# A change to a kernel

A Trainium2 kernel in raw Bass. Each change is traced through the code before it is run; then its result is given, and at the end why.

## The inputs

From the reference program:

~~~python
kernel_name = 'mk_xattn_seq_d4_seqx_r8_2e4dce'
~~~

The reference program's inputs, by name, type and shape:

~~~text
x: float32 [4, 256, 256]
ctx_2048: float32 [4, 256, 256]
mask_BxS2_bf1: bool [4, 256]
L0_xattn_ln1_w: float32 [256]
L0_xattn_ln1_b: float32 [256]
L0_xattn_ln2_w: float32 [256]
L0_xattn_ln2_b: float32 [256]
L0_xattn_maa_x: float32 [256]
L0_xattn_maa_w1: float32 [256, 160]
L0_xattn_maa_w2: float32 [5, 32, 256]
L0_xattn_maa_stack: float32 [5, 256]
L0_xattn_time_decay: float32 [256]
L0_xattn_decay_w1: float32 [256, 64]
L0_xattn_decay_w2: float32 [64, 256]
L0_xattn_faaaa: float32 [32, 8]
L0_xattn_Wr: float32 [256, 256]
L0_xattn_Wk: float32 [256, 256]
L0_xattn_Wv: float32 [256, 256]
L0_xattn_Wg: float32 [256, 256]
L0_xattn_Wo: float32 [256, 256]
L0_xattn_gn_w: float32 [256]
L0_xattn_gn_b: float32 [256]
L0_xattn_ffn_maa_k: float32 [256]
L0_xattn_ffn_maa_r: float32 [256]
L0_xattn_ffn_Wk: float32 [256, 256]
L0_xattn_ffn_Wr: float32 [256, 256]
L0_xattn_ffn_Wv: float32 [256, 256]
L1_xattn_Wq: float32 [256, 256]
L1_xattn_Wk: float32 [256, 256]
L1_xattn_Wv: float32 [256, 256]
L1_xattn_Wo: float32 [256, 256]
L1_xattn_ln_gamma: float32 [256]
L1_xattn_ln_beta: float32 [256]
L1_xattn_gate: float32 [1]
L2_xattn_ln1_w: float32 [256]
L2_xattn_ln1_b: float32 [256]
L2_xattn_ln2_w: float32 [256]
L2_xattn_ln2_b: float32 [256]
L2_xattn_maa_x: float32 [256]
L2_xattn_maa_w1: float32 [256, 160]
L2_xattn_maa_w2: float32 [5, 32, 256]
L2_xattn_maa_stack: float32 [5, 256]
L2_xattn_time_decay: float32 [256]
L2_xattn_decay_w1: float32 [256, 64]
L2_xattn_decay_w2: float32 [64, 256]
L2_xattn_faaaa: float32 [32, 8]
L2_xattn_Wr: float32 [256, 256]
L2_xattn_Wk: float32 [256, 256]
L2_xattn_Wv: float32 [256, 256]
L2_xattn_Wg: float32 [256, 256]
L2_xattn_Wo: float32 [256, 256]
L2_xattn_gn_w: float32 [256]
L2_xattn_gn_b: float32 [256]
L2_xattn_ffn_maa_k: float32 [256]
L2_xattn_ffn_maa_r: float32 [256]
L2_xattn_ffn_Wk: float32 [256, 256]
L2_xattn_ffn_Wr: float32 [256, 256]
L2_xattn_ffn_Wv: float32 [256, 256]
L3_xattn_ln1_scale: float32 [256]
L3_xattn_ln1_offset: float32 [256]
L3_xattn_wq1: float32 [256, 2048]
L3_xattn_bq1: float32 [2048]
L3_xattn_wk1: float32 [256, 2048]
L3_xattn_bk1: float32 [2048]
L3_xattn_wv1: float32 [256, 2048]
L3_xattn_bv1: float32 [2048]
L3_xattn_wo1: float32 [2048, 256]
L3_xattn_bo1: float32 [256]
L3_xattn_bias_k1: float32 [1, 1, 16, 128]
L3_xattn_bias_v1: float32 [1, 1, 16, 128]
L3_xattn_ln2_scale: float32 [256]
L3_xattn_ln2_offset: float32 [256]
L3_xattn_wq2: float32 [256, 2048]
L3_xattn_bq2: float32 [2048]
L3_xattn_wk2: float32 [256, 2048]
L3_xattn_bk2: float32 [2048]
L3_xattn_wv2: float32 [256, 2048]
L3_xattn_bv2: float32 [2048]
L3_xattn_wo2: float32 [2048, 256]
L3_xattn_bo2: float32 [256]
L3_xattn_bias_k2: float32 [1, 1, 16, 128]
L3_xattn_bias_v2: float32 [1, 1, 16, 128]
L3_xattn_ln_mlp_scale: float32 [256]
L3_xattn_ln_mlp_offset: float32 [256]
L3_xattn_w_fc1: float32 [256, 1024]
L3_xattn_b_fc1: float32 [1024]
L3_xattn_w_fc2: float32 [1024, 256]
L3_xattn_b_fc2: float32 [256]
~~~

## The kernel

This version passes the check below. Parts that the changes do not touch are left out, as marked.

~~~python
from contextlib import ExitStack
import concourse.bass as bass
from concourse import mybir
F32 = mybir.dt.float32
F32R = mybir.dt.float32r
U8 = mybir.dt.uint8
ALU = mybir.AluOpType
ACT = mybir.ActivationFunctionType
AX_X = mybir.AxisListType.X
P = 128
B, T, E = 4, 256, 256
NTOK = B * T
C = E // P
TILES = NTOK // P
HALF = 512
S = 8
EPS = 1e-5
H1, D1 = 16, 16
HPC = P // D1
H3, D3 = 16, 128
KEYS = T + 2
F3 = 1024
FT = F3 // P
W1, W2, DW1, DW2 = 0, 2 * 256, 2 * 256 + 5 * 256, 2 * 256 + 5 * 256 + 2 * 128
WK, WV, WR, WG, WO, FK, FR, FV = (DW2 + 256 + 512 * i for i in range(8))
NW = FV + 512
LN1W, LN1B, LN2W, LN2B, MAAX, STACK, TD, GNW, GNB, FMK, FMR = 0, 2, 4, 6, 8, 10, 20, 22, 24, 26, 28
UCOL = 30
NV = UCOL + S
G1, B1, GATE, LN3, BFC1 = 0, 2, 4, 5, 17
BQ, BK, BIASK = (BFC1 + FT + 32 * i for i in range(3))
HMASK = BIASK + 32
NVA = HMASK + HPC
MOST_NEGATIVE = -3.0e38
MIX = [1, 0, 2, 3, 4]
POOL_K = 3
def build_program(nc, x_in, ctx_in, mask_in, prev_in, s0_in, const_in, wrk_in, vec_in, veca_in,
                  w1l_in, w3_in, wv_in, rows_in, bv_in, biasv_in, fc1_in, fc2_in, out):
    with ExitStack() as stack:
        def sem(name):
            return stack.enter_context(nc.semaphore(name))
        def sb(name, shape, dt=F32, where=stack):
            return where.enter_context(nc.sbuf_tensor(name, shape, dt))
        X = sb("X", [P, TILES, E])
        XNT = sb("XNT", [P, TILES, E])
        STAT = sb("STAT", [P, TILES, 6])
        MV = sb("MV", [P, TILES, 2])
        VE = sb("VE", [P, 3, TILES])
        CONST = sb("CONST", [P, 3, P])
        IDENT, CENTER, MEAN8 = CONST[:, 0, :], CONST[:, 1, :], CONST[:, 2, :]
        EPSC = sb("EPSC", [P, 1])
        VEC = sb("VEC", [P, 2, NV])
        VECA = sb("VECA", [P, NVA])
        PREV = sb("PREV", [P, 2, TILES])
# ... lines 55 to 62 left out
        CF = sb("CF", [P, T])
        with ExitStack() as scope:
            AR = sb("AR", [P, 14 * 2048 + 2056], F32, scope)
            WRK = sb("WRK", [P, NW], F32, scope)
        with ExitStack() as scope:
# ... lines 68 to 72 left out
            MASKB = sb("MASKB", [P, B * T], F32, scope)
            P1R = sb("P1R", [P, 4 * 2 * T], F32, scope)
            PT1 = sb("PT1", [P, 2, 2, T], F32, scope)
            VM = sb("VM", [P, 2, TILES, P], F32, scope)
            ZV = sb("ZV", [P, TILES, D1], F32, scope)
# ... lines 78 to 80 left out
            RI1 = sb("RI1", [P, 2, 2], F32, scope)
            GT = sb("GT", [P, 1], F32, scope)
            CARRY = sb("CARRY", [P, 1], F32, scope)
        P1 = P1R[:, :].rearrange("p (n k t) -> p n k t", n=4, k=2)
        XT1 = P1R[:, :].rearrange("p (c t) -> p c t", c=C)
        AOT = XT1
        with ExitStack() as scope:
            HF = sb("HF", [P, C, NTOK], F32, scope)
            Hh = sb("Hh", [P, C, NTOK], F32R, scope)
            Hl = sb("Hl", [P, C, NTOK], F32R, scope)
            WQK = sb("WQK", [P, 2, E], F32, scope)
# ... lines 92 to 106 left out
            HB = sb("HB", [P, 2, 3], F32, scope)
            BV = sb("BV", [P, 2 * D3], F32, scope)
# ... lines 109 to 117 left out
            PB = sb("PB", [P, TILES, 32], F32, scope)
            PBT = sb("PBT", [32, NTOK], F32, scope)
            BVD = sb("BVD", [P, H3, 32], F32, scope)
            WAUX = sb("WAUX", [32, E], F32, scope)
        WOALL = KV1[:, :, :].rearrange("p k (h e) -> p (k h) e", e=E)
# ... lines 123 to 127 left out
        def slot(i, n=1):
            return AR[:, i * 2048:(i + n) * 2048]
        def fm(i):
            return slot(i).rearrange("p (a t) -> p a t", a=8)
        XN = AR[:, 14 * 2048:14 * 2048 + 2056].rearrange("p (a t) -> p a t", a=8)
        SX = fm(1)
        X5 = [fm(2), fm(3), fm(4)]
        KT, VT, RT, WT = (fm(i) for i in (5, 6, 7, 8))
        KS, VS, RS, WS = (fm(i) for i in (9, 10, 11, 12))
        M1 = slot(11).rearrange("p (m t) -> p m t", m=2)
        DT = slot(13)[:, 0:NTOK]
        TH = fm(0)
        G2 = fm(13)
        RK, T1 = fm(4), fm(1)
        AK = [fm(2), fm(3)]
        MK = [fm(8), fm(0)]
        SS = [AR[:, 5 * 2048 + 2056 * i:5 * 2048 + 2056 * (i + 1)].rearrange("p (d t) -> p d t", d=S)
              for i in (0, 1)]
        AS, ATT, SQ, SD, YT = (fm(i) for i in (4, 9, 10, 11, 12))
        XK, XR, KK, KK2, RR, FT1 = (fm(i) for i in (2, 3, 4, 5, 6, 7))
        CRAW = slot(9).rearrange("p (m d) -> p m d", m=TILES)
        AT = fm(12)
        banks = [stack.enter_context(nc.psum_tensor(f"bank{i}", [P, 512], F32)) for i in range(8)]
# ... lines 151 to 175 left out
        xt_ready, q1_proj, q1_hi, q1_lo, km_hi, km_lo, vm_clear, vm_ready = (
            sem(n) for n in ("xt_ready", "q1_proj", "q1_hi", "q1_lo", "km_hi", "km_lo", "vm_clear", "vm_ready"))
        sc_ready, sc_masked, sc_max, p1_ready, p1_inv, p1_scaled, p1_turned, pt_out, pv_done = (
            sem(n) for n in ("sc_ready", "sc_masked", "sc_max", "p1_ready", "p1_inv", "p1_scaled", "p1_turned",
                             "pt_out", "pv_done"))
        ao_turned, out1_ready = sem("ao_turned"), sem("out1_ready")
# ... lines 182 to 201 left out
        def lnw(li, col, c):
            return VEC[:, li, col + c:col + c + 1]
# ... lines 204 to 217 left out
        def ln_act(act, n):
            act.wait_ge(ln_var, n + 1)
            nc.scalar.activation(VE[:, 1, :], VE[:, 0, :], ACT.Sqrt).then_inc(ln_root, 1)
        def turn(pe, src, c, hf):
            for k in range(4):
                last = nc.tensor.transpose(banks[2 * c + hf][:, k * P:(k + 1) * P],
                                           src[:, 4 * hf + k, c * P:(c + 1) * P], IDENT)
            last.then_inc(turned, 1)
        def ln_turn(pe, n):
            for hf in range(2):
                pe.wait_ge(ln_rows, TILES * n + 4 * hf + 4)
                for c in range(C):
                    turn(pe, XNT, c, hf)
        TURN_ORDER = [(c, hf) for hf in range(2) for c in range(C)]
        def g_par(j):
            return j % 2
        PRODUCT_BANKS = (3, 5, 6, 7)
        PROJ = [[("v", 1), ("qk", 4)], [("v", 2), ("qk", 5)], [("v", 3), ("qk", 6)], [("qk", 7)], [("qk", 8)],
                [("qk", 9)], [("qk", 10)], [("v", 4), ("qk", 11)]]
        PROLOGUE = [("qk", 0), ("qk", 1), ("v", 0), ("qk", 2), ("qk", 3)]
        def slots(case):
            return [[x for x in PROJ[s] if case != "last" or s < 4]
                    + ([("o", s - 3)] if case != "first" or s >= 3 else []) for s in range(8)]
        def flat(case):
            return [x for y in slots(case) for x in y]
        def earlier(line):
            step = {"qk": 8, "v": 4, "o": 8}
            return [(k, n - step[k]) for k, n in line]
        def products(case, s):
# ... lines 247 to 249 left out
            elif case == "end":
                at, before = len(PROLOGUE + flat("first") + flat("last")), flat("last")[-4:]
                line = todo = [("o", 5), ("o", 6), ("o", 7)]
            else:
                at = len(PROLOGUE) + (0 if case == "first" else len(flat("first")))
                before = PROLOGUE[-4:] if case == "first" else earlier(flat("steady")[-4:])
                line, todo = flat(case), slots(case)[s]
                k = sum(len(y) for y in slots(case)[:s])
                return [(*x, PRODUCT_BANKS[(at + k + m) % 4], (before + line)[k + m]) for m, x in enumerate(todo)]
            return [(*x, PRODUCT_BANKS[(at + m) % 4], (before + line)[m]) for m, x in enumerate(todo)]
        def wait_taken(eng, I, product):
            if product is not None:
                kind, n = product
                if kind == "qk":
                    eng.wait_ge(qk_lo, 8 * I + n + 1)
                elif kind == "v":
                    eng.wait_ge(v_added, 4 * I + n + 1)
                else:
                    eng.wait_ge(o_added, 8 * I + n + 1)
        def attention_pairs(eng, a, pair):
            pair(8 * a, "first")
            with eng.Fori(8 * a + 1, 8 * a + 7) as i:
                pair(i, "steady")
            pair(8 * a + 7, "last")
        def lagged(case, s, lag):
            return not (case == "first" and s < lag)
        @block.sync
        def _(sp):
# ... lines 278 to 284 left out
            def to_scan(src, dst, name):
                for b in range(B):
                    for c in range(C):
                        p0 = 32 * b + 16 * c
                        sp.dma_start(dst[p0:p0 + 16, :, :], src[:, 4 * c + b, :]).then_inc(moved[name], 16)
            def rwkv_moves(li):
                for n, (src, dst, name) in enumerate(((WT, WS, "w"), (KT, KS, "k"), (VT, VS, "v"),
                                                      (RT, RS, "r"))):
                    if name == "w":
                        sp.wait_ge(decay_e, 4 * (li + 1))
                    else:
                        sp.wait_ge(proj_out, 18 * li + 2 + 4 * (n + 1))
                    to_scan(src, dst, name)
# ... lines 298 to 307 left out
            def load_qk(H):
                sp.dma_start(WQK[:, :, :], w3_in[bass.ds(H, 1), :, 0:2, :].rearrange("o p w e -> p (o w) e")
                             ).then_inc(ld_wqk, 16)
            def load_wo(H):
                sp.dma_start(WO3[:, :], w3_in[bass.ds(H, 1), :, 2, :].rearrange("o p e -> p (o e)")).then_inc(ld_wo3, 16)
            def load_wv(I):
                sp.dma_start(WV3[:, :, :], wv_in[bass.ds(I, 1), :, :, :].rearrange("o p c e -> p (o c) e")
                             ).then_inc(ld_wv, 16)
            def load_bv(I):
                sp.dma_start(BV[:, :], bv_in[bass.ds(I, 1), :].to_broadcast([P, 2 * D3])).then_inc(ld_bv, 16)
            def load_aux(a):
                sp.dma_start(WOALL, w3_in[H3 * a:H3 * (a + 1), :, 2, :].rearrange("h p e -> p h e")).then_inc(ld_wo, 16)
                sp.dma_start(BVD[:, :, :], biasv_in[a]).then_inc(ld_aux, 16)
                sp.wait_ge(waux_out, a + 1)
                sp.dma_start(WAUX[16:17, :], rows_in[a:a + 1, :]).then_inc(ld_bo, 16)
# ... lines 323 to 372 left out
        def _(pe):
            def proj(bank, w, col, rhs, hf, m=0, stride=E):
                for c in range(C):
                    last = nc.tensor.matmul(banks[bank][:, :], w[:, col + stride * c + P * m:col + stride * c + P * m + P],
                                            rhs[:, 4 * c + 2 * hf:4 * c + 2 * hf + 2, :], start=(c == 0),
                                            stop=(c == C - 1))
                return last
            def rows(bank, w, rhs, pair):
                for k in range(2):
                    m = 2 * pair + k
                    for c in range(C):
                        last = nc.tensor.matmul(banks[bank][:, k * E:(k + 1) * E],
                                                rhs[:, 4 * c + m // 2, (m % 2) * P:(m % 2) * P + P],
                                                w[:, c * E:(c + 1) * E], start=(c == 0), stop=(c == C - 1))
                return last
# ... lines 388 to 402 left out
            def rwkv(li, n_ln, xs):
# ... lines 404 to 410 left out
                def mix(n):
                    j = MIX[n]
                    for q in range(4):
                        c, hf = q // 2, q % 2
                        if n:
                            pe.wait_ge(mix_scaled, 20 * li + 4 * n + q - 3)
                        nc.tensor.matmul(banks[q][:, :], WRK[:, W2 + 256 * j + P * c:W2 + 256 * j + P * c + P],
                                         M1[:, j // 4, hf * HALF:(hf + 1) * HALF], start=True,
                                         stop=True).then_inc(mix_ready, 1)
                def project(n, col):
                    pe.wait_ge(x5_ready, 20 * li + 4 * (n + 1))
                    for q in range(4):
                        if n == 1:
                            pe.wait_ge(decay_e, 4 * li + q + 1)
                        else:
                            pe.wait_ge(proj_out, 18 * li + 2 + 4 * (n - 1) + q + 1)
                        proj(4 + q, WRK, col, X5[n % 3], q % 2, q // 2).then_inc(proj_ready, 1)
# ... lines 428 to 444 left out
                for k in range(9):
                    for q in range(4):
                        if k == 0:
                            pe.wait_ge(bonus_ready, li + 1)
                            src = T1
                        else:
                            pe.wait_ge(read_out, 8 * li + k)
                            src = MK[(k - 1) % 2]
# ... lines 453 to 482 left out
            def unit_scores(i, j, c):
                g, h, b = 8 * i + j, 2 * i + j // 4, j % 4
                if b in (0, 2):
                    pe.wait_ge(km_lo, 2 * h + 1 + b // 2)
                if not (isinstance(i, int) and g < 2):
                    pe.wait_ge(sc_max, g - 1)
                for tt in range(2):
                    qs = slice((2 * b + tt) * P, (2 * b + tt) * P + P)
                    ks = slice(b * T, (b + 1) * T)
                    for n, (q, k) in enumerate(((Q1h, KMh), (Q1h, KMl), (Q1l, KMh))):
                        last = nc.tensor.matmul(banks[g_par(j)][:, tt * T:(tt + 1) * T], q[:, c, qs],
                                                k[:, (j // 4) % 2, ks], start=(n == 0), stop=(n == 2))
                last.then_inc(sc_ready, 1)
            def unit_turn(i, j):
                g = 8 * i + j
                pe.wait_ge(p1_scaled, g + 1)
                if not (isinstance(g, int) and g < 2):
                    pe.wait_ge(pt_out, g - 1)
                for ss in range(2):
                    for tt in range(2):
                        last = nc.tensor.transpose(banks[2 + g_par(j)][:, ss * T + tt * P:ss * T + (tt + 1) * P],
                                                   P1[:, j % 4, tt, ss * P:(ss + 1) * P], IDENT)
                last.then_inc(p1_turned, 1)
            def unit_values(i, j, c):
                g, h, b = 8 * i + j, 2 * i + j // 4, j % 4
                first = isinstance(h, int) and h % HPC == 0
                if b == 0:
                    pe.wait_ge(vm_ready, 2 * h + 2)
                pe.wait_ge(pt_out, g + 1)
                for ss in range(2):
                    last = nc.tensor.matmul(banks[4 + 2 * c + b // 2][:, (b % 2) * T:(b % 2 + 1) * T],
                                            VM[:, (j // 4) % 2, 2 * b + ss, :],
                                            PT1[:, g_par(j), ss, :], start=(first and ss == 0), stop=(ss == 1),
                                            skip_group_check=True)
                last.then_inc(pv_done, 1)
            def audio():
                pe.wait_ge(x_sum, 8)
                for c, hf in TURN_ORDER:
                    turn(pe, X, c, hf)
                pe.wait_ge(xt_ready, 4)
                for q in range(4):
                    proj(4 + q, W1L[:, 0, :, :].rearrange("p c e -> p (c e)"), 0,
                         XT1[:, :, :].rearrange("p c (b t) -> p (c b) t", b=B), q % 2, q // 2).then_inc(q1_proj, 1)
                pe.wait_ge(q1_lo, 4)
                def body(i, c):
                    c_before = 0 if isinstance(i, int) and i == 4 else c
                    for j in range(8):
                        unit_scores(i, j, c)
                        if not (isinstance(i, int) and 8 * i + j < 2):
                            unit_turn(i, j - 2)
                        if not (isinstance(i, int) and 8 * i + j < 3):
                            unit_values(i, j - 3, c_before if j < 3 else c)
                for c in range(C):
                    body(4 * c, c)
                    with pe.Fori(4 * c + 1, 4 * c + 4) as i:
                        body(i, c)
                unit_turn(8, -2)
                unit_values(8, -3, 1)
                unit_turn(8, -1)
                unit_values(8, -2, 1)
                unit_values(8, -1, 1)
                pe.wait_ge(ao_turned, 4)
                for pair in range(4):
                    rows(pair, W1L[:, 3, :, :].rearrange("p c e -> p (c e)"),
                         AOT[:, :, :].rearrange("p c (b t) -> p (c b) t", b=B), pair).then_inc(out1_ready, 1)
            context()
            rwkv(0, 1, 0)
            audio()
            rwkv(1, 3, 12)
            def three(out_, lh, ll, rh, rl, first, last):
                nc.tensor.matmul(out_, lh, rh, start=first, stop=False)
                nc.tensor.matmul(out_, lh, rl, start=False, stop=False)
                return nc.tensor.matmul(out_, ll, rh, start=False, stop=last)
            def product(I, kind, n, bank, before):
                wait_taken(pe, I, before)
                if kind == "qk":
                    pr, hf, w = (n // 4) % 2, (n // 2) % 2, n % 2
                    pe.wait_ge(wqk_lo, 2 * I + n // 4 + 1)
                    rh, rl = ((Hh, Hl), (CTh, CTl))[w]
                    for c in range(C):
                        cs, ts = slice(c * D3, (c + 1) * D3), slice(hf * HALF, (hf + 1) * HALF)
                        last = three(banks[bank][:, :], WQKh[:, pr, w, cs], WQKl[:, pr, w, cs], rh[:, c, ts],
                                     rl[:, c, ts], c == 0, c == C - 1)
                    last.then_inc(qk_full, 1)
                elif kind == "v":
                    pe.wait_ge(wv_lo, I + n // 4 + 1)
                    for k in range(2):
                        for c in range(C):
                            ts = slice((2 * (n % 4) + k) * P, (2 * (n % 4) + k + 1) * P)
                            last = three(banks[bank][:, k * 2 * D3:(k + 1) * 2 * D3], CTh[:, c, ts], CTl[:, c, ts],
                                         WVh[:, c, :], WVl[:, c, :], c == 0, c == C - 1)
                    last.then_inc(v_full, 1)
                else:
                    pr = (n // 4) % 2
                    pe.wait_ge(c3_lo, 8 * I + n + 1)
# ... lines 578 to 583 left out
            def scores3(I, s):
                par, b, G = s // 4, s % 4, 8 * I + s
                pe.wait_ge(qk_lo, 8 * I + 4 * par + 2 * (b // 2) + 2)
                pe.wait_ge(key_lo, 2 * I + par + 1)
                for tt in range(2):
                    if not (isinstance(G, int) and G < 1):
                        pe.wait_ge(p3_ready, 2 * G - 1 + tt)
                    ts = slice((2 * b + tt) * P, (2 * b + tt + 1) * P)
                    three(banks[tt][:, 0:KEYS], Q3h[:, par, ts], Q3l[:, par, ts], K3h[:, par, b, :],
                          K3l[:, par, b, :], True, True).then_inc(s3_ready, 1)
            def turn3(I, s):
                G = 8 * I + s
                pe.wait_ge(p3_scaled, 2 * G + 2)
                if not (isinstance(G, int) and G < 1):
                    pe.wait_ge(pt3_lo, G)
                for ss in range(2):
                    for tt in range(2):
                        last = nc.tensor.transpose(banks[2][:, ss * T + tt * P:ss * T + (tt + 1) * P],
                                                   P3[:, s % 2, tt, ss * P:(ss + 1) * P], IDENT)
                last.then_inc(p3_turned, 1)
            def values3(I, s):
                G, b, ds_ = 8 * I + s, s % 4, slice((s // 4 % 2) * D3, (s // 4 % 2 + 1) * D3)
                pe.wait_ge(pt3_lo, G + 1)
                pe.wait_ge(v_lo, 4 * I + (b + 1 if s >= 0 else b - 3))
                if not (isinstance(G, int) and G < 1):
                    pe.wait_ge(c3_lo, G)
                for ss in range(2):
                    m = 2 * b + ss
                    last = three(banks[4][:, 0:T], V3h[:, m, ds_], V3l[:, m, ds_],
                                 PT3h[:, s % 2, ss, :], PT3l[:, s % 2, ss, :], ss == 0, ss == 1)
                last.then_inc(c3_ready, 1)
            def pair(I, case):
# ... lines 616 to 630 left out
            def bias_products(a):
                pe.wait_ge(ld_wo, 16 * (a + 1))
                pe.wait_ge(ld_aux, 16 * (a + 1))
                for h in range(H3):
                    last = nc.tensor.matmul(banks[4][0:32, 0:E], BVD[:, h, :], WOALL[:, h, :], start=(h == 0),
                                            stop=(h == H3 - 1))
                last.then_inc(aux_ready, 1)
# ... lines 638 to 693 left out
        def _(act):
# ... lines 695 to 713 left out
            def shifted_rows(li, n_ln, n_turn, w, b, prev):
                ln_act(act, n_ln)
                nc.scalar.copy(XN[:, :, 0], PREV[:, prev, :]).then_inc(xn_ready, 1)
                for i, (c, hf) in enumerate(TURN_ORDER):
                    act.wait_ge(turned, 4 * n_turn + i + 1)
                    nc.scalar.activation(XN[:, 4 * c + 2 * hf:4 * c + 2 * hf + 2, 1:T + 1],
                                         banks[2 * c + hf][:, :].rearrange("p (b t) -> p b t", b=2), ACT.Identity,
                                         scale=lnw(li, w, c), bias=lnw(li, b, c)).then_inc(xn_ready, 1)
            def take(q, dst, func=ACT.Copy, sem_=None, **kw):
                c, hf = q // 2, q % 2
                return nc.scalar.activation(dst[:, 4 * c + 2 * hf:4 * c + 2 * hf + 2, :],
                                            banks[4 + q][:, :].rearrange("p (b t) -> p b t", b=2), func, **kw)
            def rwkv(li, n_ln, n_turn):
# ... lines 727 to 749 left out
                for k in range(S):
                    if k >= 2:
                        act.wait_ge(read_out, 8 * li + k - 1)
                    else:
                        act.wait_ge(moved["v" if k else "k"], 128 * (li + 1))
                        act.wait_ge(moved["r"], 128 * (li + 1))
                    nc.scalar.copy(SS[k % 2][:, :, 0], S0[:, S * k:S * k + S]).then_inc(state0, 1)
# ... lines 757 to 774 left out
                    sl = slice(4 * c + 2 * hf, 4 * c + 2 * hf + 2)
                    nc.scalar.activation(KK2[:, sl, :], KK[:, sl, :], ACT.Square).then_inc(fk_sq, 1)
                for pair in range(4):
                    act.wait_ge(fr_ready, 4 * li + pair + 1)
                    nc.scalar.activation(RR[:, 2 * pair:2 * pair + 2, :],
                                         banks[pair][:, :].rearrange("p (b t) -> p b t", b=2), ACT.Tanh,
                                         scale=0.5).then_inc(fr_th, 1)
            def audio():
                for i, (c, hf) in enumerate(TURN_ORDER):
                    act.wait_ge(turned, 16 + i + 1)
                    nc.scalar.copy(XT1[:, c, hf * HALF:(hf + 1) * HALF], banks[2 * c + hf][:, :]).then_inc(xt_ready, 1)
                nc.scalar.activation(GT[:, :], VECA[:, GATE:GATE + 1], ACT.Tanh).then_inc(gate_done, 1)
                for q in range(4):
                    act.wait_ge(q1_proj, q + 1)
                    nc.scalar.copy(Q1h[:, q // 2, (q % 2) * HALF:(q % 2 + 1) * HALF], banks[4 + q][:, :]).then_inc(q1_hi, 1)
                def weights(i, j):
                    g = 8 * i + j
                    act.wait_ge(sc_max, g + 1)
                    for tt in range(2):
                        last = nc.scalar.activation(P1[:, j % 4, tt, :], P1[:, j % 4, tt, :], ACT.Exp,
                                                    scale=D1 ** -0.5, bias=NS1[:, g_par(j), tt:tt + 1],
                                                    accum_out=RS1[:, g_par(j), tt:tt + 1])
                    last.then_inc(p1_ready, 1)
                def take_turned(i, j):
                    g = 8 * i + j
                    act.wait_ge(p1_turned, g + 1)
                    if not (isinstance(g, int) and g < 2):
                        act.wait_ge(pv_done, g - 1)
                    nc.scalar.copy(PT1[:, g_par(j), :, :],
                                   banks[2 + g_par(j)][:, :].rearrange("p (s t) -> p s t", s=2)).then_inc(pt_out, 1)
                def body(i):
                    for j in range(8):
                        if not (isinstance(i, int) and 8 * i + j < 2):
                            take_turned(i, j - 2)
                        weights(i, j)
                body(0)
                with act.Fori(1, 8) as i:
                    body(i)
                take_turned(8, -2)
                take_turned(8, -1)
                for q in range(4):
                    act.wait_ge(pv_done, 4 * H1 - 2 + 2 * (q % 2) if q >= 2 else 2 * H1)
                    nc.scalar.copy(AOT[:, q // 2, (q % 2) * HALF:(q % 2 + 1) * HALF],
                                   banks[4 + q][:, :]).then_inc(ao_turned, 1)
            context()
            rwkv(0, 1, 2)
            audio()
            rwkv(1, 3, 5)
            def qk_high(H, par):
                act.wait_ge(ld_wqk, 16 * (H + 1))
                nc.scalar.copy(WQKh[:, par, :, :], WQK[:, :, :]).then_inc(wqk_hi, 1)
            def wo_high(H, par):
                act.wait_ge(ld_wo3, 16 * (H + 1))
                if not (isinstance(H, int) and H < 2):
                    act.wait_ge(o_full, 4 * H - 4)
                nc.scalar.copy(WOh[:, par, :], WO3[:, :]).then_inc(wo_hi, 1)
            def wv_high(I):
                act.wait_ge(ld_wv, 16 * (I + 1))
                nc.scalar.copy(WVh[:, :, :], WV3[:, :, :]).then_inc(wv_hi, 1)
            def key_bias(H, par):
                act.wait_ge(hb_ready, H + 1)
                nc.scalar.copy(K3h[:, par, :, T:KEYS],
                               HB[:, par, 2:3].unsqueeze(2).to_broadcast([P, B, 2])).then_inc(key_hi, 1)
            def take_high(I, kind, n, bank, before):
                if kind == "qk":
                    pr, hf = (n // 4) % 2, (n // 2) % 2
                    act.wait_ge(hb_ready, 2 * I + n // 4 + 1)
                    act.wait_ge(qk_full, 8 * I + n + 1)
                    if n % 2 == 0:
                        nc.scalar.activation(Q3h[:, pr, hf * HALF:(hf + 1) * HALF], banks[bank][:, :], ACT.Identity,
                                             bias=HB[:, pr, 0:1]).then_inc(qk_hi, 1)
                    else:
                        nc.scalar.activation(K3h[:, pr, 2 * hf:2 * hf + 2, 0:T],
                                             banks[bank][:, :].rearrange("p (b t) -> p b t", b=2), ACT.Identity,
# ... lines 849 to 853 left out
            def turned_high(I, s):
                act.wait_ge(p3_turned, 8 * I + s + 1)
                nc.scalar.copy(PT3h[:, s % 2, :, :],
                               banks[2][:, :].rearrange("p (s t) -> p s t", s=2)).then_inc(pt3_hi, 1)
            def weights3(I, s):
                G = 8 * I + s
                act.wait_ge(s3_shift, G + 1)
                if not (isinstance(G, int) and G < 2):
                    act.wait_ge(p3_bias, G - 1)
                    act.wait_ge(p3_turned, G - 1)
                for tt in range(2):
                    nc.scalar.activation(P3[:, s % 2, tt, 0:T + 1], banks[tt][:, 0:T + 1], ACT.Exp,
                                         scale=D3 ** -0.5, bias=NS3[:, s % 2, tt:tt + 1],
                                         accum_out=RS3[:, s % 2, tt:tt + 1]).then_inc(p3_ready, 1)
            def context_high(I, s):
                act.wait_ge(c3_ready, 8 * I + s + 1)
                nc.scalar.copy(C3h[:, (s // 4) % 2, (s % 4) * T:(s % 4 + 1) * T], banks[4][:, 0:T]).then_inc(c3_hi, 1)
            def pair(I, case):
                final = isinstance(I, int) and I == 15
                for s in range(8):
                    todo = [x for x in products(case, s) if x[0] != "o"]
# ... lines 875 to 881 left out
                    if lagged(case, s, 2):
                        context_high(I, s - 2)
                    if s == 0 and not final:
                        qk_high(2 * I + 2, 0)
                    if s == 4 and not final:
                        qk_high(2 * I + 3, 1)
                    if s % 4 == 1:
                        wo_high(2 * I + s // 4, s // 4)
                    if s == 1:
                        key_bias(2 * I + 1, 1)
                    if s == 5 and not final:
                        key_bias(2 * I + 2, 0)
                    if s == 3 and not final:
                        wv_high(I + 1)
            for a in range(2):
# ... lines 897 to 934 left out
        def _(dve):
            def context():
                nc.vector.memset(EPSC[:, :], EPS).then_inc(eps_set, 1)
                dve.wait_ge(ld_c, 16)
                ln_dve(dve, 0, CRAW)
                for i, (c, hf) in enumerate(TURN_ORDER):
                    dve.wait_ge(ct_hi, i + 1)
                    v = slice(hf * HALF, (hf + 1) * HALF)
                    nc.vector.tensor_tensor(CTl[:, c, v], banks[2 * c + hf][:, :], CTh[:, c, v].bitcast(F32),
                                            ALU.subtract).then_inc(ct_lo, 1)
            def add_rows(sem_, n0, first_bank):
                for pair in range(4):
                    dve.wait_ge(sem_, n0 + pair + 1)
                    nc.vector.tensor_tensor(X[:, 2 * pair:2 * pair + 2, :],
                                            banks[first_bank + pair][:, :].rearrange("p (m d) -> p m d", m=2),
                                            X[:, 2 * pair:2 * pair + 2, :], ALU.add).then_inc(x_sum, 1)
            def rwkv(li, n_ln, xs):
# ... lines 952 to 991 left out
                for k in range(S):
                    if k < S - POOL_K:
# ... lines 994 to 997 left out
                        dve.wait_ge(outer_dve, (S - POOL_K) * li + k + 1)
                    else:
                        dve.wait_ge(outer_pool, POOL_K * li + k - (S - POOL_K) + 1)
                    dve.wait_ge(state0, 8 * li + k + 1)
# ... lines 1002 to 1052 left out
            def audio():
# ... lines 1054 to 1067 left out
                def values_in(h, par, c):
                    if not (isinstance(h, int) and h < 2):
                        dve.wait_ge(pv_done, 4 * h - 4)
                    else:
                        dve.wait_ge(vm_clear, 2)
                    for value, k in ((ZV[:, :, :], (h - 2) % HPC if isinstance(h, int) else h - 2 - HPC * c),
                                     (V1[:, :, bass.ds(D1 * h, D1)], h - HPC * c)):
                        nc.vector.tensor_scalar(VM[:, par, :, bass.ds(D1 * k, D1)], value, 1.0, None,
                                                ALU.mult).then_inc(vm_ready, 1)
                def keys_high(h, par, c):
                    nc.vector.tensor_scalar(KMh[:, par, :], K1[:, c, :], VECA[:, bass.ds(HMASK + h - 8 * c, 1)],
                                            None, ALU.mult).then_inc(km_hi, 1)
                def keys_low(h, par, c, hf):
                    v = slice(hf * HALF, (hf + 1) * HALF)
                    dve.wait_ge(km_hi, h + 1)
                    nc.vector.scalar_tensor_tensor(KMl[:, par, v], K1[:, c, v],
                                                   VECA[:, bass.ds(HMASK + h - 8 * c, 1)],
                                                   KMh[:, par, v].bitcast(F32), ALU.mult,
                                                   ALU.subtract).then_inc(km_lo, 1)
                def body(i, c, c_next, last=False):
                    for j in range(8):
                        g, b = 8 * i + j, j % 4
                        dve.wait_ge(sc_ready, g + 1)
                        if not (isinstance(g, int) and g < 4):
                            dve.wait_ge(p1_turned, g - 3)
                        nc.vector.memset(CARRY[:, :], 0.0)
                        for tt in range(2):
                            nc.vector.tensor_tensor_reduce(P1[:, j % 4, tt, :],
                                                           banks[g_par(j)][:, tt * T:(tt + 1) * T],
                                                           MASKB[:, b * T:(b + 1) * T], 1.0, MOST_NEGATIVE,
                                                           ALU.add, ALU.max,
                                                           NM1[:, g_par(j), tt:tt + 1]).then_inc(sc_masked, 1)
                        dve.wait_ge(sc_masked, 2 * g + 2)
                        nc.vector.tensor_scalar(NS1[:, g_par(j), :], NM1[:, g_par(j), :], -D1 ** -0.5, None,
                                                ALU.mult).then_inc(sc_max, 1)
                        if b == 0:
                            values_in(2 * i + j // 4, j // 4, c)
                        if b and not (last and j > 4):
                            h, par, c_ = 2 * i + j // 4 + 1, (j // 4 + 1) % 2, c if j < 4 else c_next
                            if b == 1:
                                keys_high(h, par, c_)
                            else:
                                keys_low(h, par, c_, b - 2)
                        dve.wait_ge(p1_ready, g + 1)
                        nc.vector.reciprocal(RI1[:, g_par(j), :], RS1[:, g_par(j), :]).then_inc(p1_inv, 1)
                keys_high(0, 0, 0)
                keys_low(0, 0, 0, 0)
                keys_low(0, 0, 0, 1)
                for c in range(C):
                    body(4 * c, c, c)
                    with dve.Fori(4 * c + 1, 4 * c + 3) as i:
                        body(i, c, c)
                    body(4 * c + 3, c, 1, c == 1)
                dve.wait_ge(gate_done, 1)
                for pair in range(4):
                    dve.wait_ge(out1_ready, pair + 1)
                    nc.vector.scalar_tensor_tensor(X[:, 2 * pair:2 * pair + 2, :],
                                                   banks[pair][:, :].rearrange("p (m d) -> p m d", m=2),
                                                   GT[:, 0:1], X[:, 2 * pair:2 * pair + 2, :], ALU.mult,
                                                   ALU.add).then_inc(x_sum, 1)
                dve.wait_ge(x_sum, 12)
            context()
            dve.wait_ge(ld_x, 16)
            dve.wait_ge(ld_small, 80)
            dve.wait_ge(turned, 8)
            rwkv(0, 1, 0)
            audio()
            rwkv(1, 3, 12)
            def take_low(I, kind, n, bank, before):
                if kind == "qk":
                    pr, hf = (n // 4) % 2, (n // 2) % 2
                    dve.wait_ge(qk_hi, 8 * I + n + 1)
                    if n % 2 == 0:
                        v = slice(hf * HALF, (hf + 1) * HALF)
                        nc.vector.scalar_tensor_tensor(Q3l[:, pr, v], banks[bank][:, :],
                                                       HB[:, pr, 0:1],
                                                       Q3h[:, pr, v].bitcast(F32), ALU.add,
                                                       ALU.subtract).then_inc(qk_lo, 1)
                    else:
                        v = slice(2 * hf, 2 * hf + 2)
                        nc.vector.scalar_tensor_tensor(K3l[:, pr, v, 0:T],
# ... lines 1149 to 1152 left out
                elif kind == "v":
                    dve.wait_ge(v_full, 4 * I + n + 1)
                    dve.wait_ge(ld_bv, 16 * (I + n // 4 + 1))
                    if not (isinstance(I, int) and 4 * I + n < 2):
                        dve.wait_ge(v_lo, 4 * I + n - 1)
                    nc.vector.tensor_tensor(V3[:, n % 2, :, :],
                                            banks[bank][:, :].rearrange("p (m d) -> p m d", m=2),
                                            BV[:, :].unsqueeze(1).to_broadcast([P, 2, 2 * D3]),
                                            ALU.add).then_inc(v_added, 1)
                else:
                    v = slice(2 * (n % 4), 2 * (n % 4) + 2)
                    dve.wait_ge(o_full, 8 * I + n + 1)
                    nc.vector.tensor_tensor(X[:, v, :], banks[bank][:, :].rearrange("p (m d) -> p m d", m=2),
                                            X[:, v, :], ALU.add).then_inc(o_added, 1)
            def row_max(I, s):
                G = 8 * I + s
                for tt in range(2):
                    dve.wait_ge(s3_ready, 2 * G + tt + 1)
                    nc.vector.tensor_reduce(NM3[:, s % 2, tt:tt + 1], banks[tt][:, 0:T + 1], AX_X,
                                            ALU.max).then_inc(s3_max, 1)
                dve.wait_ge(s3_max, 2 * G + 2)
                nc.vector.tensor_scalar(NS3[:, s % 2, :], NM3[:, s % 2, :], -D3 ** -0.5, None,
                                        ALU.mult).then_inc(s3_shift, 1)
            def turned_low(I, s):
                dve.wait_ge(pt3_hi, 8 * I + s + 1)
                nc.vector.tensor_tensor(PT3l[:, s % 2, :, :],
                                        banks[2][:, :].rearrange("p (s t) -> p s t", s=2),
                                        PT3h[:, s % 2, :, :].bitcast(F32), ALU.subtract).then_inc(pt3_lo, 1)
            def invert(I, s):
                dve.wait_ge(p3_ready, 16 * I + 2 * s + 2)
                nc.vector.reciprocal(RI3[:, s % 2, :], RS3[:, s % 2, :]).then_inc(p3_inv, 1)
            def keep_bias(I, s, a):
                b, h = s % 4, 2 * I - 16 * a + s // 4
                dve.wait_ge(p3_scaled, 16 * I + 2 * s + 2)
                nc.vector.tensor_scalar(PB[:, 2 * b:2 * b + 2, bass.ds(h, 1)], P3[:, s % 2, :, T:T + 1], 1.0,
                                        None, ALU.mult).then_inc(p3_bias, 1)
            def context_low(I, s):
                pr, v = (s // 4) % 2, slice((s % 4) * T, (s % 4 + 1) * T)
                dve.wait_ge(c3_hi, 8 * I + s + 1)
                nc.vector.tensor_tensor(C3l[:, pr, v], banks[4][:, 0:T], C3h[:, pr, v].bitcast(F32),
                                        ALU.subtract).then_inc(c3_lo, 1)
            def head_biases(H, par):
                nc.vector.tensor_scalar(HB[:, par, :], VECA[:, BQ:HMASK].rearrange("p (w h) -> p w h", w=3)
                                        [:, :, bass.ds(H, 1)], 1.0, None, ALU.mult).then_inc(hb_ready, 1)
            def key_bias_low(H, par):
                dve.wait_ge(key_hi, H + 1)
                nc.vector.tensor_tensor(K3l[:, par, :, T:KEYS],
                                        HB[:, par, 2:3].unsqueeze(2).to_broadcast([P, B, 2]),
                                        K3h[:, par, :, T:KEYS].bitcast(F32), ALU.subtract).then_inc(key_lo, 1)
            for a in range(2):
                def pair(I, case):
                    final = isinstance(I, int) and I == 15
                    for s in range(8):
                        todo = [x for x in products(case, s) if x[0] != "o"]
# ... lines 1207 to 1209 left out
                        if lagged(case, s, 4):
                            n = s - 4
                            if s:
                                take_low(I, *[x for x in products(case, s - 1) if x[0] == "o"][0])
                            else:
                                take_low(I - 1, *[x for x in products("steady", 7) if x[0] == "o"][0])
                        if todo and todo[0][0] == "v":
# ... lines 1217 to 1224 left out
                        if lagged(case, s, 2):
                            context_low(I, s - 2)
                        if s == 0 and not final:
                            dve.wait_ge(qk_lo, 8 * I + 4)
                            dve.wait_ge(key_hi, 2 * I + 1)
                            dve.wait_ge(key_lo, 2 * I + 1)
                            head_biases(2 * I + 2, 0)
                        if s == 1:
                            dve.wait_ge(hb_ready, 2 * I + 2)
                            key_bias_low(2 * I + 1, 1)
                        if s == 4 and not final:
                            dve.wait_ge(qk_lo, 8 * I + 8)
                            dve.wait_ge(key_lo, 2 * I + 2)
                            head_biases(2 * I + 3, 1)
                        if s == 5 and not final:
                            dve.wait_ge(hb_ready, 2 * I + 3)
                            key_bias_low(2 * I + 2, 0)
# ... lines 1242 to 1283 left out
        def _(pool):
# ... lines 1285 to 1298 left out
            def audio():
                def scale(i, j):
                    pool.wait_ge(p1_inv, 8 * i + j + 1)
                    nc.gpsimd.tensor_tensor(P1[:, j % 4, :, :], P1[:, j % 4, :, :],
                                            RI1[:, g_par(j), :].unsqueeze(2).to_broadcast([P, 2, T]),
                                            ALU.mult).then_inc(p1_scaled, 1)
                with pool.Fori(0, 8) as i:
                    for j in range(8):
                        scale(i, j)
# ... lines 1308 to 1310 left out
            def qk_low(H, par):
                pool.wait_ge(wqk_hi, H + 1)
                nc.gpsimd.tensor_tensor(WQKl[:, par, :, :], WQK[:, :, :], WQKh[:, par, :, :].bitcast(F32),
                                        ALU.subtract).then_inc(wqk_lo, 1)
            def wo_low(H, par):
                pool.wait_ge(wo_hi, H + 1)
                nc.gpsimd.tensor_tensor(WOl[:, par, :], WO3[:, :], WOh[:, par, :].bitcast(F32),
                                        ALU.subtract).then_inc(wo_lo, 1)
            def wv_low(I):
                pool.wait_ge(wv_hi, I + 1)
                nc.gpsimd.tensor_tensor(WVl[:, :, :], WV3[:, :, :], WVh[:, :, :].bitcast(F32),
                                        ALU.subtract).then_inc(wv_lo, 1)
            def values_low(I, n):
                m = 2 * (n % 4)
                pool.wait_ge(v_hi, 4 * I + n + 1)
                nc.gpsimd.tensor_tensor(V3l[:, m:m + 2, :], V3[:, n % 2, :, :],
                                        V3h[:, m:m + 2, :].bitcast(F32), ALU.subtract).then_inc(v_lo, 1)
            def scale(I, s):
                pool.wait_ge(p3_inv, 8 * I + s + 1)
                for tt in range(2):
                    nc.gpsimd.tensor_tensor(P3[:, s % 2, tt, 0:T + 1], P3[:, s % 2, tt, 0:T + 1],
                                            RI3[:, s % 2, tt:tt + 1].to_broadcast([P, T + 1]),
                                            ALU.mult).then_inc(p3_scaled, 1)
            def pair(I, case):
                final = isinstance(I, int) and I == 15
                for s in range(8):
                    scale(I, s)
                    for x in products(case, s):
                        if x[0] == "v":
                            values_low(I, x[1])
                    if s == 0 and not final:
                        qk_low(2 * I + 2, 0)
                    if s == 4 and not final:
                        qk_low(2 * I + 3, 1)
                    if s % 4 == 1:
                        wo_low(2 * I + s // 4, s // 4)
                    if s == 3 and not final:
                        wv_low(I + 1)
            qk_low(0, 0)
# ... lines 1350 to 1354 left out
def kernel(**inputs):
# ... lines 1356 to 1359 left out
    def cols(v):
        return v.reshape(-1, P).T
    def wt(w):
        return w.reshape(C, P, -1).transpose(1, 0, 2).reshape(P, -1)
    def padded(w, shape):
        z = np.zeros(shape, np.float32)
        z[:w.shape[0], :w.shape[1]] = w
        return z
    def bias_columns(v):
        z = np.zeros((P, H3, 32), np.float32)
        for h in range(H3):
            z[:, h, h] = v[h]
        return z
    def rwkv_weights(p):
        w2 = np.zeros((P, 5, E), np.float32)
        for j in range(5):
            w2[32 * (j % 4):32 * (j % 4) + 32, j] = a[p + "maa_w2"][j]
        parts = [wt(padded(a[p + "maa_w1"], (E, 256))), w2.reshape(P, -1), wt(padded(a[p + "decay_w1"], (E, P))),
                 padded(a[p + "decay_w2"], (P, E))]
        parts += [wt(a[p + n].T) for n in ("Wk", "Wv", "Wr", "Wg", "Wo", "ffn_Wk", "ffn_Wr", "ffn_Wv")]
        return np.concatenate(parts, 1)
    def rwkv_vectors(p):
        parts = [cols(a[p + n]) for n in ("ln1_w", "ln1_b", "ln2_w", "ln2_b", "maa_x")]
        parts += [cols(a[p + "maa_stack"].reshape(-1))]
        parts += [cols(a[p + n]) for n in ("time_decay", "gn_w", "gn_b", "ffn_maa_k", "ffn_maa_r")]
        return np.concatenate(parts + [np.tile(a[p + "faaaa"], (B, 1))], 1)
    q = "L3_xattn_"
    head_of = np.arange(P)[:, None] // D1 == np.arange(HPC)[None, :]
    veca = [cols(a["L1_xattn_ln_gamma"]), cols(a["L1_xattn_ln_beta"]), np.tile(a["L1_xattn_gate"], (P, 1))]
# ... lines 1389 to 1416 left out
    for name in arrays:
        arrays[name] = np.ascontiguousarray(arrays[name])
        args.append(nc.dram_tensor(f"in_{name}", arrays[name].shape, mybir.dt.from_np(arrays[name].dtype),
                                   kind="ExternalInput").ap())
    args.append(nc.dram_tensor("out_x", (B, T, E), F32, kind="ExternalOutput").ap())
# ... lines 1422 to 1425 left out
~~~

## The check

Each version is built for the chip and then run in the instruction-level simulator with its race detector on. The run must end, and the outputs must be finite and agree with the reference within bounds. A version can fail by a data race, a semaphore race, a deadlock, NaN or inf, wrong values, a read of memory that it has not written, or a refusal by the build. The simulator fills memory that was never written with NaN and refuses most reads of bytes that still belong to an earlier tile.

## Change 1, to the kernel above

~~~diff
--- before.py
+++ after.py
@@ -512,7 +512,7 @@
                 for ss in range(2):
                     last = nc.tensor.matmul(banks[4 + 2 * c + b // 2][:, (b % 2) * T:(b % 2 + 1) * T],
                                             VM[:, (j // 4) % 2, 2 * b + ss, :],
-                                            PT1[:, g_par(j), ss, :], start=(first and ss == 0), stop=(ss == 1),
+                                            PT1[:, g_par(j), ss, :], start=(first and b % 2 == 0 and ss == 0), stop=(ss == 1),
                                             skip_group_check=True)
                 last.then_inc(pv_done, 1)
             def audio():
@@ -528,16 +528,16 @@
                     c_before = 0 if isinstance(i, int) and i == 4 else c
                     for j in range(8):
                         unit_scores(i, j, c)
+                        if not (isinstance(i, int) and 8 * i + j < 3):
+                            unit_values(i, j - 3, c_before if j < 3 else c)
                         if not (isinstance(i, int) and 8 * i + j < 2):
                             unit_turn(i, j - 2)
-                        if not (isinstance(i, int) and 8 * i + j < 3):
-                            unit_values(i, j - 3, c_before if j < 3 else c)
                 for c in range(C):
                     body(4 * c, c)
                     with pe.Fori(4 * c + 1, 4 * c + 4) as i:
                         body(i, c)
+                unit_values(8, -3, 1)
                 unit_turn(8, -2)
-                unit_values(8, -3, 1)
                 unit_turn(8, -1)
                 unit_values(8, -2, 1)
                 unit_values(8, -1, 1)
@@ -804,9 +804,9 @@
                                    banks[2 + g_par(j)][:, :].rearrange("p (s t) -> p s t", s=2)).then_inc(pt_out, 1)
                 def body(i):
                     for j in range(8):
+                        weights(i, j)
                         if not (isinstance(i, int) and 8 * i + j < 2):
                             take_turned(i, j - 2)
-                        weights(i, j)
                 body(0)
                 with act.Fori(1, 8) as i:
                     body(i)
~~~

### Trace

1. The hunks, in order.
- `unit_values`: `start` becomes `first and b % 2 == 0 and ss == 0`; touches banks 4 to 7.
- PE `body`: `unit_values(i, j - 3)` moves ahead of `unit_turn(i, j - 2)`; touches `pt_out`, `pv_done`, `p1_scaled`, `p1_turned`, PT1, banks 2 and 3.
- PE tail: `unit_values(8, -3, 1)` moves ahead of `unit_turn(8, -2)`.
- ACT `body`: `weights(i, j)` moves ahead of `take_turned(i, j - 2)`; touches P1, RS1, NS1, `sc_max`, `p1_ready`, `pt_out`.

2. The start flag. Unit g = 8i + j writes bank `4 + 2c + b // 2`, columns `(b % 2) * 256` onward, on 128 partitions. `first` holds for h = 0 (units 0 to 3, c = 0) and h = 8 (units 32 to 35, c = 1). Bank 4: unit 0, ss 0 starts; ss 1 adds; unit 1 now has no start. Does unit 1 add onto the old `q1_proj` data in columns 256 to 511? The Trainium skill, "PSUM — Partial Sum Buffer", states that a first matmul clears the written-bits over the whole 2 KiB bank on the quadrants written, and that a later matmul overwrites where the bit is clear. So unit 1, ss 0 overwrites and ss 1 adds. Unit 4 (h = 1, b = 0) finds columns 0 to 255 still set and accumulates. The columns are disjoint, which the page's idiom demands. Banks 5, 6 and 7 are started by units 2, 32 and 34. `skip_group_check=True` is on the call.

3. A conflict with the passing code: by that rule, unit 1's old start would drop head 0's bits, and unit 4 would overwrite head 0. With h an integer, `first` is false for unit 4. Yet the old version passes, so how the simulator scopes the clear is open; if it cleared only the written columns, unit 1 would now add onto stale projections. The printed lines do not settle this; the skill's rule favours the new flag. The risk is wrong values only, met at the end.

4. Progress on PE and ACT. PE step g: scores(g) needs `sc_max >= g - 1`; values(g-3) needs `pt_out >= g - 2`; turn(g-2) needs `p1_scaled >= g - 1`. ACT step g: weights(g) needs `sc_max >= g + 1`, then take(g-2) needs `p1_turned >= g - 1` and `pv_done >= g - 3`. Step 3: values(0) needs take(0), in ACT step 2, after weights(2); that needs DVE step 2, which needs scores(2) and reciprocal(1). take(0) needs turn(0), PE step 2. All are earlier. Step 20: values(17) needs take(17), which needs weights(19), turn(17) at PE step 19 and values(15) at PE step 18. DVE step 19 needs `p1_turned >= 16`, and for h = 5 at step 20 `pv_done >= 16`. No cycle forms. `vm_ready >= 2h + 2` at PE step 4h + 3 comes from DVE step 4h. Tail: values(61) needs take(61), ACT step 63, needing turn(61) from PE step 63; turn(62) and turn(63) follow. The run can end.

5. PT1 and banks 2, 3. take(g) waits `pv_done >= g - 1` before rewriting its parity; values(g) waits `pt_out >= g + 1`; turn(g) waits `pt_out >= g - 1`. These waits are unchanged and close both buffers.

6. RS1. weights(g) writes `accum_out=RS1[:, g_par(j), tt:tt + 1]`; reciprocal(g-2) on DVE reads the same slot. Before, take(g-2) stood ahead of weights(g), and its `p1_turned >= g - 1` came through `p1_scaled` and `p1_inv` from reciprocal(g-2). Now weights(g) has only `sc_max >= g + 1`, plus ACT's earlier take(g-3), which implies reciprocal(g-3), the other parity. Does `sc_max` cover reciprocal(g-2)? Its `tensor_scalar` is at DVE step g, later in the queue. DVE step g waits `sc_ready >= g + 1`: scores(g) follows turn(g-3) on PE, again only reciprocal(g-3). `p1_turned >= g - 3` gives g-4. DVE never waits on `p1_inv` here. For g = 2: weights(2) overwrites RS1 parity 0, and no semaphore chain reaches reciprocal(0). Only queue position remains. The Trainium skill, "PSUM — Partial Sum Buffer", calls the Vector queue strict FIFO, and `dve.wait_ge(sc_masked, 2 * g + 2)` awaits later Vector instructions, but whether their completion implies the earlier read finished, the Trainium skill does not say. The write-after-read is unordered by any wait.

7. NS1, NM1, P1. NS1(g) is written after DVE waited `p1_ready >= g`, closed. P1 slot `j % 4` for weights(g) is ordered by `sc_max` after `sc_masked`, and DVE's `p1_turned >= g - 3` guards reuse. RI1(g) is written after `p1_ready >= g + 1`; scale(g-2) on Pool reads that parity. Before, weights(g) followed take(g-2), implying scale(g-2). Now DVE's knowledge at reciprocal(g) reaches scale(g-3) only. For g = 2: reciprocal(2) writes `RI1[:, 0, :]` after weights(2), while Pool's scale(0) reads it; scores(2) precedes turn(0), and take(0) follows weights(2). Nothing, not even queue order, links them across engines.

8. The parts of `audio` left out on DVE precede the loop and are not relied on.

9. Weighing. The RI1 write by reciprocal(2) against Pool's scale(0) is a cross-engine access pair with no ordering, recurring every unit; the RS1 pair of step 6 may be flagged slightly earlier. Both precede any value fault from step 3, and no deadlock forms. A data race is expected.

Verdict before the run: it fails with a data race (chance of passing: 5 in 100).

### Result

The version failed with a data race.

~~~text
RaceCondition: Single-core race (core 0)
WRITE(RI1) without proper synchronization with prior op READ(RI1) which is Pool instruction #29, but this WRITE is only synchronized with Pool instructions through #28.
Prior Instruction I-9108 :  PL TensorTensor wait:S[p1_inv]>=R[Pool_tmp_9105] out=[dt.float32@P1R_set:[[2048, 128], [1, 512]]] in=[dt.float32@P1R_set:[[2048, 128], [1, 512]], dt.float32@RI1_set:[[4, 128], [1, 2], [0, 256]]] op=AluOpType.mult  update:S[p1_scaled]++1
Current Instruction I-6345 : DVE Reciprocal wait:S[p1_ready]>=3 out=[dt.float32@RI1_set:[[4, 128], [1, 2]]] in=[dt.float32@RS1_set:[[4, 128], [1, 2]]]  update:S[p1_inv]++1
~~~

## Trying a fix

Step 7 of the trace found this fault. The current instruction, DVE Reciprocal with `p1_ready` >= 3, is its reciprocal(2) writing `RI1[:, 0, :]`; the prior one, Pool instruction #29, is its scale(0), while DVE is synchronized with Pool only through #28.

~~~diff
--- before.py
+++ after.py
@@ -1091,4 +1091,6 @@
                         if not (isinstance(g, int) and g < 4):
                             dve.wait_ge(p1_turned, g - 3)
+                        if not (isinstance(g, int) and g < 2):
+                            dve.wait_ge(p1_scaled, g - 1)
                         nc.vector.memset(CARRY[:, :], 0.0)
                         for tt in range(2):
~~~

At DVE step g, `p1_scaled` >= g - 1 proves scale(g-2) done before reciprocal(g) rewrites RI1. Standing ahead of `sc_max`, it also orders weights(g)'s RS1 write after reciprocal(g-2). scale(g-2) needs only `p1_inv` from an earlier DVE step, so no cycle arises. The open risk is the new start flag: if the simulator clears only written columns, unit 1 adds onto stale projections and gives wrong values. Chance of passing: 66 in 100.

The patched version passed the check.

The run confirms that the wait closes the RI1 race and that no deadlock or second fault follows in the check; the patched version was not run on a chip. The patch cures the fault and adds more order than RI1 needs: masking of unit g, and through `sc_max` its `weights`, now follow scale(g-2). Directly before the reciprocal, the wait would still close RI1. The pass does not settle how the simulator scopes the start flag's clear.

## Why change 1 failed

The rule is in the Trainium skill, "Trainium Architecture — The Big Picture": engines run in parallel and are ordered only by semaphores. Before the change, `take_turned(i, j - 2)` stood ahead of `weights(i, j)`, and its `p1_turned` wait carried Pool's scale through `p1_ready` to DVE. A chip is exposed too: a late scale(0) would multiply its P1 slot by unit 2's reciprocals (not run).

The trace in hindsight. Step 7 decided it and named the pair that was reported. Step 6's closing claim, that the RS1 write-after-read is unordered by any wait, does not hold for the check: weights(g) waits on `sc_max`, raised by a DVE instruction later than reciprocal(g-2). In the failing run weights(2) had already rewritten RS1, since it raises the `p1_ready` that reciprocal(2) waits on, and no race was reported there.

The patched version also puts an explicit chain behind that pair. scale(g-2) waits on `p1_inv` from reciprocal(g-2), and DVE now waits on `p1_scaled` before it raises `sc_max` for unit g.

The patched version keeps the new `start` flag, so step 3's doubt is no failure of the check. Why the old flag also passed stays open.

To carry over. When two calls swap places in one engine's loop in raw Bass, list what the semaphore of the call that moved up used to imply through the waits of the call it overtook. Check each double-buffered tile on other engines, small ones such as RI1 included, whose reuse depended on that chain.
